# A change to a kernel

A Trainium2 kernel in raw Bass. Each change is traced through the code before it is run; then its result is given, and at the end why.

## The inputs

From the reference program:

~~~python
kernel_name = 'mk_decoder_postln_d4_seqx_r4_945b3a'
~~~

The reference program's inputs, by name, type and shape:

~~~text
x: float32 [16, 128, 256]
ctx_1024: float32 [16, 128, 256]
L0_attn_qkv_w: float32 [256, 768]
L0_attn_qkv_b: float32 [768]
L0_attn_out_w: float32 [256, 256]
L0_attn_out_b: float32 [256]
L0_attn_proj: float32 [16, 16, 64]
L0_xattn_Wq: float32 [256, 256]
L0_xattn_Wk: float32 [256, 256]
L0_xattn_Wv: float32 [256, 256]
L0_ffn_ln1_w: float32 [256]
L0_ffn_ln1_b: float32 [256]
L0_ffn_in_proj_w: float32 [768, 256]
L0_ffn_in_proj_b: float32 [768]
L0_ffn_out_proj_w: float32 [256, 256]
L0_ffn_out_proj_b: float32 [256]
L0_ffn_ln2_w: float32 [256]
L0_ffn_ln2_b: float32 [256]
L0_ffn_router_w: float32 [8, 256]
L0_ffn_w1: float32 [8, 256, 512]
L0_ffn_w2: float32 [8, 512, 256]
L1_attn_norm_w: float32 [256]
L1_attn_Wq: float32 [256, 256]
L1_attn_Wk: float32 [256, 128]
L1_attn_Wv: float32 [256, 128]
L1_attn_Wo: float32 [256, 256]
L1_attn_gate: float32 []
L1_attn_log_temperature: float32 []
L1_xattn_w: float32 [1, 1, 256]
L1_xattn_u: float32 [1, 1, 256]
L1_ffn_wr: float32 [256]
L1_ffn_br: float32 []
L1_ffn_W1: float32 [8, 256, 1024]
L1_ffn_b1: float32 [8, 1024]
L1_ffn_W2: float32 [8, 1024, 256]
L1_ffn_b2: float32 [8, 256]
L2_attn_qkv_w: float32 [256, 768]
L2_attn_c1: float32 []
L2_attn_c2: float32 []
L2_attn_conv1_w: float32 [4, 1, 3]
L2_attn_gn_g: float32 [4]
L2_attn_gn_b: float32 [4]
L2_attn_conv2_w: float32 [1, 4, 3]
L2_attn_conv2_b: float32 [1]
L2_attn_ch_w1: float32 [256, 64]
L2_attn_ch_b1: float32 [64]
L2_attn_ch_w2: float32 [64, 256]
L2_attn_ch_b2: float32 [256]
L2_attn_proj_w: float32 [256, 256]
L2_attn_proj_b: float32 [256]
L2_xattn_Wq: float32 [256, 256]
L2_xattn_bq: float32 [256]
L2_xattn_Wk: float32 [256, 256]
L2_xattn_bk: float32 [256]
L2_xattn_Wv: float32 [256, 256]
L2_xattn_bv: float32 [256]
L2_xattn_Wo: float32 [256, 256]
L2_xattn_bo: float32 [256]
L2_ffn_router_w: float32 [8, 256]
L2_ffn_router_bias: float32 [8]
L2_ffn_sw1: float32 [256, 512]
L2_ffn_sw3: float32 [256, 512]
L2_ffn_sw2: float32 [512, 256]
L2_ffn_ew1: float32 [8, 256, 256]
L2_ffn_ew2: float32 [8, 256, 256]
L3_attn_in_proj_w: float32 [1024, 256]
L3_attn_conv_w: float32 [512, 1, 4]
L3_attn_conv_b: float32 [512]
L3_attn_x_proj_w: float32 [544, 512]
L3_attn_dt_proj_w: float32 [512, 512]
L3_attn_dt_proj_b: float32 [512]
L3_attn_A_log: float32 [512, 16]
L3_attn_D: float32 [512]
L3_attn_out_proj_w: float32 [256, 512]
L3_ffn_k0: bool [512, 1024]
L3_ffn_k1: bool [1024, 1024]
L3_ffn_k2: bool [1024, 256]
L3_ffn_s0: float32 []
L3_ffn_s1: float32 []
L3_ffn_s2: float32 []
~~~

## The kernel

This version passes the check below. Parts that the changes do not touch are left out, as marked.

~~~python
from contextlib import ExitStack
import concourse.bass as bass
from concourse import mybir
F32 = mybir.dt.float32
BF16 = mybir.dt.bfloat16
I32 = mybir.dt.int32
U8 = mybir.dt.uint8
ALU = mybir.AluOpType
ACT = mybir.ActivationFunctionType
AX_X = mybir.AxisListType.X
P = 128
NB = 4
# ... lines 13 to 19 left out
EPS = 1e-5
# ... lines 21 to 23 left out
GROUPS = 4
# ... lines 25 to 31 left out
    def __init__(self, eng, sem):
        self.eng, self.sem, self.n = eng, sem, 0
# ... lines 34 to 41 left out
class Net:
    def __init__(self, nc, cx, params, cols, consts):
        self.nc, self.cx, self.params, self.cols = nc, cx, params, cols
# ... lines 45 to 52 left out
        self.var = sb("ln_var_eps", [P, NB])
        self.rvar = sb("ln_inverse_var", [P, NB])
        self.rstd = sb("ln_rstd", [P, NB])
# ... lines 56 to 65 left out
        self.before = sb("earlier_expert", [P, EXPERTS * EXPERTS])
# ... lines 67 to 71 left out
        self.w_room = [sb(f"weights{i}", [P, n]) for i, n in enumerate(cols["room"])]
# ... lines 73 to 83 left out
    def scratch(self, sub):
        return lambda name, shape, dt=F32: sub.enter_context(
            self.nc.sbuf_tensor(f"{self.stage}{self.group}_{name}", shape, dt))
    def signals(self, n):
        assert n <= 46
        return self.pool[:n]
# ... lines 90 to 94 left out
        room, at = PLACES[sub]
# ... lines 96 to 104 left out
def transposes(pe, net, src, banks, done, src_ready=None, before=0):
# ... lines 106 to 127 left out
    def __init__(self, net, signals, banks=(0, 1)):
        self.net, self.banks = net, banks
        self.var_ready, self.rstd_ready, self.x_ready, self.xT_in_psum = signals
    def run_dve(self, dve, chain, add, g=0):
        net, nc = self.net, self.net.nc
# ... lines 133 to 148 left out
        net, nc = self.net, self.net.nc
# ... lines 150 to 157 left out
        net = self.net
# ... lines 159 to 164 left out
    at = net.table_loads % 8
# ... lines 166 to 172 left out
def inverse_root_dve(net, chain, out, of, room):
    nc = net.nc
    chain(nc.vector.tensor_scalar(out.bitcast(I32), of.bitcast(I32), 1, None, ALU.logical_shift_right))
    chain(nc.vector.tensor_scalar(out.bitcast(I32), out.bitcast(I32), -1.0, FIRST_GUESS, ALU.mult, ALU.add))
    for _ in range(3):
        chain(nc.vector.tensor_tensor(room, out, out, ALU.mult))
        chain(nc.vector.scalar_tensor_tensor(out=room, in0=room, scalar=-0.5, in1=of, op0=ALU.mult, op1=ALU.mult))
        chain(nc.vector.scalar_tensor_tensor(out=out, in0=room, scalar=1.5, in1=out, op0=ALU.add, op1=ALU.mult))
class Norms:
    def __init__(self, net, sb, name, rstd_ready):
        self.net, self.rstd_ready = net, rstd_ready
        self.stats, self.mv = sb(name + "_stats", [P, SEQUENCES, 6]), sb(name + "_mean_var", [P, SEQUENCES, 2])
        self.var, self.rstd, self.room = (sb(name + n, [P, SEQUENCES]) for n in ("_var", "_rstd", "_room"))
    def take(self, chain, n, src):
        chain.step(self.net.nc.vector.bn_stats(self.stats[:, n, :], src))
    def root(self, chain, g):
        nc, of = self.net.nc, slice(NB * g, NB * (g + 1))
# ... lines 190 to 200 left out
class Heads16:
    SIDE = (5, 6, 7)
    STEPS = SEQUENCES + 5
    def __init__(self, net, sub, signals, masked, scale, first, pieces, by_act, steps=STEPS):
        self.STEPS = steps
        self.net, self.masked, self.scale, self.first, self.pieces = net, masked, scale, first, pieces
# ... lines 207 to 230 left out
    def run_pool(self):
        nc, more = self.net.nc, self.values[1]
        nc.gpsimd.memset(more[:, :, :, DH], 1.0).then_inc(self.ones_ready, 1)
        nc.gpsimd.memset(more[:, :, :, DH + 1:SLOT], 0.0).then_inc(self.ones_ready, 1)
# ... lines 235 to 254 left out
        net, done = self.net, 0
# ... lines 256 to 310 left out
    def run_act(self, act, take, rest=None):
# ... lines 312 to 335 left out
    def run_dve(self, dve, chain, take, rest, between=None):
        net, nc = self.net, self.net.nc
# ... lines 338 to 374 left out
    first = [("v", 0, 0), ("v", 0, 1)] if k == 0 else []
# ... lines 376 to 379 left out
FIRST_PIECES = [(kind, 0, m) for kind in "kq" for m in range(4)]
# ... lines 381 to 401 left out
    kind, of = (("x", g - 2), ("c", g - 1), ("y", g - 1), ("", -1))[b]
# ... lines 403 to 407 left out
    def __init__(self, net, sb):
        self.net = net
        self.decay, self.bonus = sb("decay", [P, FT]), sb("bonus", [P, FT])
        self.decays = sb("decays", [P, FT, NB * PAD])
        self.ek, self.ekv = sb("exp_k", [P, NB, PAD]), sb("exp_k_v", [P, NB, PAD])
        self.scans = sb("scans", [P, 4, NB, PAD])
        self.out = sb("quotient", [P, T])
# ... lines 415 to 462 left out
        mult = self.decays[:, n % FT, :]
# ... lines 464 to 473 left out
        nc, f, at = self.net.nc, n % FT, n - self.units[0]
# ... lines 475 to 502 left out
    def __init__(self, net, banks, signals, order, by_act):
        self.net, self.banks, self.by_act = net, banks, by_act
        self.filled, self.taken_act, self.taken_dve = signals
        self.number = {p: n for n, p in enumerate(order)}
        self.act_upto, self.dve_upto = [], []
        for p in order:
            self.act_upto.append((self.act_upto or [0])[-1] + by_act(p))
            self.dve_upto.append((self.dve_upto or [0])[-1] + (not by_act(p)))
# ... lines 511 to 524 left out
def l0_attn(net, prefetch):
# ... lines 526 to 531 left out
    STEPS = 2 * PAIRS + 7
# ... lines 533 to 538 left out
        of = (("x", (k - 8) // 2), ("y", (k - 4) // 2)) if k % 2 == 0 else (("v", k // 2 + 1), ("c", (k - 3) // 2))
# ... lines 540 to 826 left out
                def take(src, kind, g, i):
                    if kind == "k":
                        return nc.scalar.activation(heads.kT[g % 2][:, i, :], src, ACT.Relu,
                                                    bias=w["one_rows"][:, 0:1])
                    return nc.scalar.activation(heads.qT[g % 2][:, i, :], src, ACT.Relu)
# ... lines 832 to 838 left out
                def take(src, kind, g, i):
                    return nc.vector.tensor_scalar(heads.v_heads(g, i),
                                                   src.rearrange("p (b h d) -> p b h d", b=2, h=NH),
                                                   0.0, None, ALU.max)
# ... lines 843 to 884 left out
        first = [("h", 0, 0), ("h", 0, 1)] + FIRST_PIECES + [("h", 1, 0), ("h", 1, 1)]
# ... lines 886 to 892 left out
        before, after = Norms(net, sb, "h", h_root), Norms(net, sb, "x", rstd_ready)
# ... lines 894 to 942 left out
                def take(src, kind, g, i):
                    if kind == "k":
                        return nc.scalar.activation(heads.kT[g % 2][:, i, :], src, ACT.Identity,
                                                    bias=w["bk"][:, i:i + 1])
                    if kind == "q":
                        return nc.scalar.activation(heads.qT[g % 2][:, i, :], src, ACT.Identity,
                                                    bias=w["bq"][:, i:i + 1])
                    if kind == "c":
                        return nc.scalar.copy(cT[:, 0, :], src)
                    ln = "ln1" if kind == "h" else "ln2"
                    return nc.scalar.activation(net.xT_all[:, g, 0, :], src, ACT.Identity,
                                                scale=w[ln + "_w"][:, 0:1], bias=w[ln + "_b"][:, 0:1])
# ... lines 955 to 1094 left out
class Routing:
    def __init__(self, net, sb, name, top_k):
        self.net, self.top_k, self.cols = net, top_k, EXPERT_COLS[name]
        self.tiles = tile_count(top_k)
        wide = [P, SEQUENCES, EXPERTS]
        self.mask = sb("chosen_mask", wide, BF16)
        self.sofar = sb("chosen_so_far", [P, SEQUENCES + 1, EXPERTS], BF16)
        self.rank, self.gates, self.picked = (sb(n, wide) for n in ("slots", "gates", "picked"))
        self.slot = [sb(f"slot{k}", [P, SEQUENCES]) for k in range(top_k)]
        self.slot_no = [sb(f"slot_number{k}", [P, SEQUENCES], I32) for k in range(top_k)]
        self.weight = [sb(f"slot_gate{k}", [P, SEQUENCES]) for k in range(top_k)]
        self.counts, self.need, self.upto, self.part = (sb(n, [P, EXPERTS]) for n in (
            "counts", "tiles_needed", "tiles_up_to", "part"))
        self.whole = sb("whole_tiles", [P, EXPERTS], I32)
        self.past = [sb(f"past{i}", [P, self.tiles, EXPERTS], BF16) for i in range(2)]
        self.expert, self.first, self.row = (sb(n, [P, self.tiles]) for n in ("tile_expert", "tile_first", "tile_row"))
        self.table = sb("tile_table", [P, 2, self.tiles], I32)
        self.scattered = net.scattered
        self.rows_moved = net.rows_moved
        net.rows_moved += top_k
# ... lines 1115 to 1145 left out
        tt = nc.vector.tensor_tensor
# ... lines 1147 to 1160 left out
        tt = nc.vector.tensor_tensor
# ... lines 1162 to 1167 left out
    def table_dve(self, chain):
        net, nc = self.net, self.net.nc
        tt, ts = nc.vector.tensor_tensor, nc.vector.tensor_scalar
# ... lines 1171 to 1192 left out
        net, nc = self.net, self.net.nc
# ... lines 1194 to 1201 left out
class Sparse:
    XT, HIDDEN, OUT = (0, 1), (2, 3, 4, 7), (5, 6)
    def __init__(self, net, sub, name, signals, routing, n_hidden, func, rooms, scale=None, bias=False):
        top_k = routing.top_k
        self.net, self.name, self.top_k, self.n, self.func = net, name, top_k, n_hidden, func
        self.rooms, self.x_rooms, self.scale, self.bias = rooms, min(rooms, 4), scale, bias
        self.tiles = tile_count(top_k)
        (self.xT_in_psum, self.xT_ready, self.hidden_in_psum, self.hidden_ready, self.out_in_psum,
         self.out_ready) = signals[4:10]
        self.stored, self.x_loaded, self.w_loaded = signals[10:12], signals[12:16], signals[16:16 + rooms]
        self.scattered, self.gathered = net.scattered, net.gathered
        self.rows_moved = routing.rows_moved
        self.cols = EXPERT_COLS[name]
        self.slot_no, self.weight, self.table = routing.slot_no, routing.weight, routing.table
        sb = net.scratch(sub)
        self.xt = [sb(f"tile_x{i}", [P, 2, D]) for i in range(self.x_rooms)]
        room = sb("tile_weights", [P, max(rooms * self.cols, top_k * SEQUENCES * D)])
        self.w = [room[:, i * self.cols:(i + 1) * self.cols] for i in range(rooms)]
        self.rows = [tiles(room[:, k * SEQUENCES * D:(k + 1) * SEQUENCES * D], SEQUENCES) for k in range(top_k)]
        self.xT = [sb(f"tile_xT{i}", [P, FT, TILE]) for i in range(2)]
        self.hidden = [sb(f"hidden{i}", [P, n_hidden, TILE]) for i in range(2)]
        self.y = [sb(f"tile_y{i}", [P, 2, D]) for i in range(2)]
# ... lines 1224 to 1228 left out
        at = 2 * self.n * D + m
        return self.w[t % self.rooms][:, at:at + 1]
    def b2(self, t):
        at = 2 * self.n * D + self.n
# ... lines 1233 to 1235 left out
    def run_sp(self, sp, prefetch, at_tile={}):
        net = self.net
# ... lines 1238 to 1245 left out
        def load_w(t):
# ... lines 1247 to 1251 left out
            sp.dma_start(self.w[t % self.rooms],
                         net.params[self.name + "_experts"][:, bass.ds(at, self.cols)]).then_inc(
# ... lines 1254 to 1256 left out
        sp.wait_ge(self.scattered, 16 * SEQUENCES * (self.rows_moved + self.top_k))
# ... lines 1258 to 1272 left out
            engine.wait_ge(self.stored[i], 16 * ((self.tiles + 1 - i) // 2))
# ... lines 1274 to 1279 stand in the diff
                    self.rows[k][:, b, :], None, net.slots_dram,
                    bass.IndirectOffsetOnAxis(ap=self.slot_no[k][:, b:b + 1], axis=0)).then_inc(
                        self.gathered[b // NB], 16)
    def run_pe(self, pe):
        net, units = self.net, self.n // 2
        per_xT = 1 if self.scale is None else 2
# ... lines 1286 to 1324 left out
        net, units = self.net, self.n // 2
# ... lines 1326 to 1339 left out
    def run_dve(self, dve):
        net, nc = self.net, self.net.nc
# ... lines 1342 to 1354 left out
        for t in range(self.tiles):
# ... lines 1356 to 1365 left out
                ins = nc.vector.tensor_copy(self.y[t % 2][:], bank)
# ... lines 1367 to 1373 stand in the diff
                return nc.vector.tensor_tensor(net.r[:, b, :], base[:, n, :], self.rows[0][:, n, :], ALU.add)
            chain(nc.vector.scalar_tensor_tensor(
                out=net.r[:, b, :], in0=self.rows[0][:, n, :], scalar=self.weight[0][:, n:n + 1],
                in1=base[:, n, :], op0=ALU.mult, op1=ALU.add))
            return nc.vector.scalar_tensor_tensor(
                out=net.r[:, b, :], in0=self.rows[1][:, n, :], scalar=self.weight[1][:, n:n + 1],
# ... lines 1380 to 1398 stand in the diff
        take(out)
PLACES_IN_BLOCK = P // SEQUENCES
class Homes:
    def __init__(self, net):
        self.net = net
        room = net.ctx_room[1][:].rearrange("p b d -> p (b d)")
        self.slot_no = [room[:, k * SEQUENCES:(k + 1) * SEQUENCES].bitcast(I32) for k in range(2)]
        self.weight = [room[:, k * SEQUENCES:(k + 1) * SEQUENCES] for k in range(2, 4)]
        at = 4 * SEQUENCES
        self.pick_seq = room[:, at:at + SEQUENCES]
        self.keep_place = room[:, at + SEQUENCES:at + SEQUENCES + PLACES_IN_BLOCK]
        self.spread = [room[:, P * (k + 1):P * (k + 2)] for k in range(4)]
        self.numbers = room[:, 5 * P:5 * P + 2 * SEQUENCES]
# ... lines 1412 to 1435 left out
def l0_ffn_experts(net, prefetch):
    nc = net.nc
    w = net.weights("l0_ffn_experts")
    with ExitStack() as sub:
        dve_steps, spread_ready, brought = net.signals(40)[37:]
        experts = Sparse(net, sub, "l0_ffn_experts", net.signals(25), net.routing, 4, ACT.Gelu, rooms=4,
                         scale=(w["ln2_w"], w["ln2_b"]))
        homes, route = Homes(net), net.routing
# ... lines 1444 to 1447 left out
        with nc.Block() as block:
# ... lines 1449 to 1462 left out
            def _(dve):
                chain = Chain(dve, dve_steps)
                homes.spread_dve(chain, [a[:] for a in route.slot + route.weight], spread_ready)
                homes.take_dve(dve, chain, BROUGHT, brought)
                nc.vector.engine_nop().then_inc(dve_steps, 1)
                experts.run_dve(dve)
    net.homes = homes
# ... lines 1470 to 1477 stand in the diff
        self.stats = sb("turn_stats", [P, rounds, 4 * NB, 6])
        self.mv = sb("turn_mean_var", [P, rounds, 4 * NB, 2])
# ... lines 1480 to 1490 stand in the diff
    def roots(self, chain, i):
# ... lines 1492 to 1513 stand in the diff
    def scale(self, i, kind, b):
        return self.rstd[:, self.ORDER.index(i), kind.start + b:kind.start + b + 1]
    def bias(self, i, kind, b):
        return self.shift[:, self.ORDER.index(i), kind.start + b:kind.start + b + 1]
def l1_attn(net, prefetch):
# ... lines 1519 to 1521 left out
    with ExitStack() as sub:
# ... lines 1523 to 1525 left out
        length, inverse, room = (sb(n, [P, NB, 6]) for n in ("square_sum", "inverse_length", "root_room"))
# ... lines 1527 to 1536 left out
        (hT_in_psum, hT_ready, qkv_in_psum, squares_ready, reduced, v_ready, ones_ready, unit_ready, unitT_in_psum,
         unitT_ready, scores_ready, max_ready, neg_ready, negT_in_psum, negT_ready, shifted_ready, exp_ready,
         sums_ready, context_ready, cT_in_psum, cT_ready, y_ready, r_ready, rstd_ready, x1_ready, gate_ready,
         wkv_in_psum, gated, added, x2_ready, temp_ready, dve_steps, *wkv_loaded) = net.signals(36)
# ... lines 1541 to 1547 stand in the diff
        route.begin(route_signals)
        keys, octave, fl, above = (sb(n, [P, SEQUENCES]) for n in ("keys", "octave", "floor", "above"))
        whole = sb("whole", [P, SEQUENCES], I32)
        ROUNDS, COUNT = (slice(0, 4), slice(4, 8), slice(8, 16)), 7
        turns = Turns(net, sb, rstd_ready)
# ... lines 1553 to 1555 left out
        def x_of(g):
            return net.x_all[:, NB * g:NB * (g + 1), :]
        with nc.Block() as block:
# ... lines 1559 to 1567 left out
            def _(pe):
                pe.wait_ge(net.ready["l1_attn"], 16)
                def turn_x(g):
                    pe.wait_ge(arrived, NB * (g + 1))
                    if g == 1:
                        pe.wait_ge(v_ready, NB)
# ... lines 1574 to 1598 left out
                def four(u, lhs_tile, rhs_tile, mask, done, shift):
# ... lines 1600 to 1610 left out
                    for a in range(4):
                        b, i = 2 * u + a // 2, a % 2
                        for j in range(2):
                            rows = slice(HD * j, HD * (j + 1))
# ... lines 1615 to 1633 left out
                def sums(g):
# ... lines 1635 to 1637 left out
                    pe.wait_ge(v_ready, NB * following)
# ... lines 1639 to 1697 left out
            def _(act):
                def take_x(g):
                    for f in range(FT):
                        act.wait_ge(hT_in_psum, 2 * g + f + 1)
# ... lines 1702 to 1720 stand in the diff
                        nc.scalar.copy(qkT[:, k, :], net.banks[UNIT_T[k]][:]).then_inc(unitT_ready, 1)
                def exponential(g):
                    if g:
                        act.wait_ge(sums_ready, NB * g)
                    for u in range(2):
                        for j in range(2):
                            act.wait_ge(shifted_ready, 4 * g + 2 * u + j + 1)
                            nc.scalar.activation(
                                probs[:, j, 2 * u:2 * u + 2, :, :].rearrange("p b i q -> p (b i q)"),
                                net.banks[SCORES[u][j]][:], ACT.Exp, scale=temp[:, 0:1]).then_inc(exp_ready, 1)
                def take_context(g):
                    if g:
                        act.wait_ge(y_ready, NB * g)
                    for f in range(FT):
                        act.wait_ge(cT_in_psum, 2 * g + f + 1)
                        nc.scalar.activation(contextT[:, f, :], net.banks[CT[f]][:], ACT.Copy,
                                             scale=w["gate"][:, 0:1]).then_inc(cT_ready, 1)
                def normalise(g, i, kind, done):
                    turns.wait(act, i)
                    for b in range(NB):
                        nc.scalar.activation(x_of(g)[:, b, :], x_of(g)[:, b, :], ACT.Identity,
                                             scale=turns.scale(i, kind, b),
                                             bias=turns.bias(i, kind, b)).then_inc(done, 1)
                def sigmoid(g):
# ... lines 1745 to 1747 left out
                    nc.scalar.activation(gate[:], x_of(g), ACT.Sigmoid).then_inc(gate_ready, 1)
                def arrive(g):
                    normalise(g, turns.round_of_new(g), turns.NEW, arrived)
                act.wait_ge(net.ready["l1_attn"], 16)
# ... lines 1752 to 1761 stand in the diff
                        take_x(g + 1)
                        take_qkv(g + 1)
                    exponential(g)
                    if g:
                        normalise(g - 1, g, turns.LN1, x1_ready)
                    if g + 1 < GROUPS:
                        take_unit(g + 1)
                    take_context(g)
                    if g:
# ... lines 1771 to 1778 stand in the diff
                normalise(GROUPS - 1, GROUPS + 1, turns.LN2, x2_ready)
            @block.vector
            def _(dve):
                chain = Chain(dve, dve_steps)
                tt, ts, stt = nc.vector.tensor_tensor, nc.vector.tensor_scalar, nc.vector.scalar_tensor_tensor
                def arrive(g):
                    dve.wait_ge(net.x_back[1][g], 16)
                    for b in range(NB):
# ... lines 1787 to 1796 stand in the diff
                        nc.vector.reduce_sum(length[:, b, :], squares[:, b, :, :], AX_X).then_inc(reduced, 1)
                    dve.wait_ge(reduced, NB * (g + 1))
# ... lines 1799 to 1805 stand in the diff
                    for b in range(NB):
                        dve.wait_ge(v_ready, NB * g + b + 1)
# ... lines 1808 to 1810 left out
                def maxima(g):
# ... lines 1812 to 1821 left out
                    ts(mx[:], mx[:], -1.0, None, ALU.mult).then_inc(neg_ready, 1)
# ... lines 1823 to 1843 left out
                def second(g):
# ... lines 1845 to 1851 left out
                    tt(x_of(g), x_of(g), gate[:], ALU.add).then_inc(added, 1)
# ... lines 1853 to 1859 left out
                def choose(i):
# ... lines 1861 to 1868 left out
                    chain(ts(down, down, float(ROWS), None, ALU.mult))
# ... lines 1870 to 1876 left out
                    route.slots_dve(chain, ROUNDS[i])
# ... lines 1878 to 1891 stand in the diff
                        second(g - 2)
                    if g:
                        residual(g - 1)
# ... lines 1895 to 1904 stand in the diff
                        keys_of(0)
# ... lines 1906 to 1910 left out
                turns.roots(chain, GROUPS)
# ... lines 1912 to 1914 left out
                turns.roots(chain, GROUPS + 1)
# ... lines 1916 to 1921 left out
            @block.gpsimd
# ... lines 1923 to 1929 stand in the diff
    net.end_sublayer()
# ... lines 1931 to 1965 left out
def l2_attn(net, prefetch):
# ... lines 1967 to 1971 left out
    with ExitStack() as sub:
# ... lines 1973 to 1978 left out
        rows_in = sb("rows", [CT_, P + 2])
# ... lines 1980 to 1986 left out
        mean = sb("feature_sums", [P, FT, NB])
# ... lines 1988 to 1998 left out
        with nc.Block() as block:
# ... lines 2000 to 2062 left out
            def _(dve):
                chain = Chain(dve, dve_steps)
                tt, ts, stt = nc.vector.tensor_tensor, nc.vector.tensor_scalar, nc.vector.scalar_tensor_tensor
# ... lines 2066 to 2155 left out
def l2_xattn(net, prefetch):
# ... lines 2157 to 2159 left out
    with ExitStack() as sub:
# ... lines 2161 to 2168 left out
        with nc.Block() as block:
# ... lines 2170 to 2204 left out
                def take(src, kind, g, i):
                    if kind == "k":
                        return nc.scalar.activation(heads.kT[g % 2][:, i, :], src, ACT.Identity,
                                                    bias=w["bk"][:, i:i + 1])
                    if kind == "q":
                        return nc.scalar.activation(heads.qT[g % 2][:, i, :], src, ACT.Identity,
                                                    bias=w["bq"][:, i:i + 1])
                    return nc.scalar.copy(cT[:, 0, :] if kind == "c" else net.xT_all[:, g, 0, :], src)
                heads.run_act(act, take)
            @block.vector
            def _(dve):
                chain = Chain(dve, dve_steps)
                dve.wait_ge(net.ready["l2_xattn"], 16)
                def take(src, kind, g, i):
                    if kind == "v":
                        bias = w["bv"].rearrange("p (h d) -> p h d", h=NH).unsqueeze(1)
                        return nc.vector.tensor_tensor(heads.v_heads(g, i),
                                                       src.rearrange("p (b h d) -> p b h d", b=2, h=NH),
                                                       bias.broadcast_to([P, 2, NH, DH]), ALU.add)
                    if kind == "y":
                        dve.wait_ge(xb_ready, g + 1)
                        x = x_all[:, NB * g + 2 * i:NB * g + 2 * i + 2, :]
                        return nc.vector.tensor_tensor(x, x, src.rearrange("p (b d) -> p b d", b=2), ALU.add)
                    return nc.vector.tensor_copy(cT[:, 1, :] if kind == "c" else net.xT_all[:, g, 1, :], src)
# ... lines 2229 to 2251 left out
def kept_for_arrival(net):
    room = net.ctx_room[0][:].rearrange("p b d -> p (b d)")
    at = [room[:, k * SEQUENCES:(k + 1) * SEQUENCES] for k in range(4)]
    return [a.bitcast(I32) for a in at[0:2]], at[2:4]
def l2_ffn(net, prefetch):
# ... lines 2257 to 2259 left out
    with ExitStack() as sub:
# ... lines 2261 to 2268 left out
        gates, every = route.gates, slice(0, SEQUENCES)
# ... lines 2270 to 2279 left out
        with nc.Block() as block:
# ... lines 2281 to 2336 left out
            def _(dve):
                chain = Chain(dve, dve_steps)
                tt, ts = nc.vector.tensor_tensor, nc.vector.tensor_scalar
# ... lines 2340 to 2392 left out
DI, STATES, TAPS = 512, 16, 4
# ... lines 2394 to 2413 left out
class StepWeights:
    BANKS = (2, 3, 4, 7)
    def __init__(self, net, signals):
        self.net, (self.in_psum, self.steps) = net, signals
        room, at = PLACES["l3_attn"]
        w = {}
        for name, n in net.cols["l3_attn"]:
            w[name] = net.w_room[room][:, at:at + n]
            at += n
        self.rank, self.dt = tiles(w["w_rank"], DT_), tiles(w["w_dt"], DT_)
        self.taps = w["w_dt"].rearrange("p (m n) -> p m n", m=DT_ * TAPS)
        self.conv_w = w["conv_w"]
# ... lines 2426 to 2432 left out
    def run_act(self, act):
        net = self.net
# ... lines 2435 to 2437 left out
        for k in range(DT_ * TAPS):
            net.nc.scalar.activation(self.taps[:, k, :], net.ident[:], ACT.Copy,
                                     scale=self.conv_w[:, k:k + 1]).then_inc(self.steps, 1)
        act.wait_ge(self.steps, DT_ + DT_ * TAPS)
def l3_attn(net, prefetch):
# ... lines 2443 to 2448 left out
    with ExitStack() as sub:
# ... lines 2450 to 2473 left out
        arrived = net.signals(39)[38]
        weights_of_step = StepWeights(net, net.signals(41)[39:])
        base = tiles(net.xT_all[:].rearrange("p g f t -> p (g f t)"), SEQUENCES)
        def rows_of(k, n):
# ... lines 2478 to 2484 stand in the diff
            return ap.rearrange("p (b t) -> p b t", b=NB)
        def x_of(g):
            return net.x_all[:, g * NB:(g + 1) * NB, :]
        def gate_by_z(engine, wait, g, m):
            wait(z_ready, g + 1)
            wait(y_taken, DT_ * (g + 1))
            engine.tensor_tensor(u[g % 3][:, m, :], u[g % 3][:, m, :], zs[:, m, :], ALU.mult).then_inc(yz_ready, 1)
        def normalise(engine, wait, g, b):
            wait(rstd_ready, g + 1)
            engine.tensor_scalar(x_of(g)[:, b, :], net.r[:, b, :], net.mv[:, b, 0:1], net.rstd[:, b:b + 1],
# ... lines 2495 to 2497 left out
        with nc.Block() as block:
# ... lines 2499 to 2613 left out
            def _(act):
# ... lines 2615 to 2678 left out
                def decay(n):
                    g, half_, s = n // UNITS, n % UNITS // STATES, n % STATES
                    for j in range(2):
# ... lines 2682 to 2685 left out
                        nc.scalar.activation(by_seq(net.banks[DECAY[j]][:])[:, :, 1:],
                                             by_seq(dt[:, m, :])[:, :, 1:], ACT.Exp,
                                             scale=a[:, m * STATES + s:m * STATES + s + 1]).then_inc(decay_ready, 1)
# ... lines 2689 to 2763 left out
            def _(dve):
                chain = Chain(dve, dve_steps)
                tt, ts, stt = nc.vector.tensor_tensor, nc.vector.tensor_scalar, nc.vector.scalar_tensor_tensor
# ... lines 2767 to 2772 left out
                def statistics(g):
# ... lines 2774 to 2778 left out
                    nc.vector.reciprocal(net.rvar[:], net.var[:]).then_inc(var_ready, 1)
# ... lines 2780 to 2797 left out
                def arrive(g):
                    for b in range(NB):
                        n = NB * g + b
                        arrival.sum_dve(dve, chain, net.r[:, b, :], base[:, n, :], n, lambda r: chain.step(
                            nc.vector.bn_stats(net.stats[:, b, :], r)))
                    chain.settle()
                    aggregate_dve(net, chain)
                    inverse_root_dve(net, chain, net.rstd[:], net.var[:], net.rvar[:])
                    for b in range(NB):
                        ts(x_of(g)[:, b, :], net.r[:, b, :], net.mv[:, b, 0:1], net.rstd[:, b:b + 1], ALU.subtract,
                           ALU.mult).then_inc(arrived, 1)
# ... lines 2809 to 2812 left out
                for g in range(GROUPS):
                    arrive(g)
                    dve.wait_ge(arrived, NB * (g + 1))
# ... lines 2816 to 2831 left out
            def _(pool):
# ... lines 2833 to 2858 left out
                def residual(g, i):
# ... lines 2860 to 2866 stand in the diff
                    lost_part(0, m)
# ... lines 2868 to 2902 left out
            def _(sp):
                sp.wait_ge(arrived, SEQUENCES)
# ... lines 2905 to 2918 left out
def l3_xattn(net, prefetch):
    nc = net.nc
    net.stage = "l3_xattn"
    with ExitStack() as sub:
# ... lines 2923 to 2925 left out
        with nc.Block() as block:
# ... lines 2927 to 2942 left out
            def _(act):
                for b in range(NB):
                    act.wait_ge(kv_in_psum, b + 1)
                    nc.scalar.activation(kv[:, b, :, :].rearrange("p f d -> p (f d)"), net.banks[2 + b][:],
                                         ACT.Copy, scale=1.0 / P).then_inc(kv_ready, 1)
# ... lines 2948 to 2958 left out
class Parts:
    def __init__(self, room):
        self.high, self.middle, self.low = room
        self.each = room
def l3_ffn(net, prefetch):
    nc = net.nc
    w = net.weights("l3_ffn")
    with ExitStack() as sub:
        sb = net.scratch(sub)
        scale = sb("scales", [P, 2])
        room = sb("sign_weights", [P, 12288], BF16)
# ... lines 2970 to 2990 left out
        with nc.Block() as block:
# ... lines 2992 to 2998 left out
            def _(pe):
# ... lines 3000 to 3002 left out
                def first(g):
# ... lines 3004 to 3050 left out
            def _(act):
# ... lines 3052 to 3059 left out
                for n in range(LAST):
# ... lines 3061 to 3069 left out
                    nc.scalar.activation(full[n % 3][:], bank(m)[:], ACT.Relu,
                                         scale=scale[:, n // 8 % 2:n // 8 % 2 + 1]).then_inc(full_ready, 1)
# ... lines 3072 to 3076 left out
            def _(dve):
# ... lines 3078 to 3114 left out
                nc.vector.tensor_scalar(scale[:, 1:2], w["s1"], 2.0, None, ALU.mult).then_inc(scale_ready, 1)
# ... lines 3116 to 3163 left out
def decoder(nc, x, ctx, out, params, cols, consts):
    with ExitStack() as cx:
        net = Net(nc, cx, params, cols, consts)
        io_done = cx.enter_context(nc.semaphore("io_done"))
        constants_ready = cx.enter_context(nc.semaphore("constants_ready"))
        zeros_ready = cx.enter_context(nc.semaphore("zeros_ready"))
        ctxT_in_psum = cx.enter_context(nc.semaphore("ctxT_in_psum"))
        taken_act = cx.enter_context(nc.semaphore("turned_taken_by_act"))
        taken_dve = cx.enter_context(nc.semaphore("turned_taken_by_dve"))
        xT_in_psum = cx.enter_context(nc.semaphore("xT_in_psum"))
        net.ready = {s: cx.enter_context(nc.semaphore(f"{s}_weights_ready")) for s in SUBLAYERS}
        net.ctx_ready = [cx.enter_context(nc.semaphore(f"ctx{i}_ready")) for i in range(2)]
# ... lines 3176 to 3181 stand in the diff
        net.x_back = [[cx.enter_context(nc.semaphore(f"x_back{i}_group{g}")) for g in range(GROUPS)]
                      for i in range(2)]
        out_stored = cx.enter_context(nc.semaphore("out_stored"))
        between = [nc.dram_tensor(f"stream{i}", x.shape, F32).ap() for i in range(2)]
        net.wkv = nc.dram_tensor("context_quotients", [GROUPS, P, FT * T], F32).ap()
        net.c_rows = nc.dram_tensor("state_outputs", [GROUPS, STATES, T], F32).ap()
        net.slots_dram = nc.dram_tensor("expert_slots", [EXPERTS * ROWS + SPARE_ROWS, D], F32).ap()
# ... lines 3189 to 3220 left out
        net.zero_slots = zero_slots
        net.store_group, net.store_across, net.store_out = store_group, store_across, store_out
        net.load_groups = load_groups
# ... lines 3224 to 3308 left out
        def routing(scope, name, top_k):
            net.routing = Routing(net, lambda n, shape, dt=F32: scope.enter_context(
                nc.sbuf_tensor(f"{name}_route_{n}", shape, dt)), name, top_k)
        with ExitStack() as early:
            room = lambda name, shape, dt=F32: early.enter_context(nc.sbuf_tensor(name, shape, dt))
# ... lines 3314 to 3335 left out
def rows(a):
# ... lines 3337 to 3355 left out
        at = (h % 8) * DH
# ... lines 3357 to 3438 left out
        return nc.dram_tensor(name, a.shape, mybir.dt.from_np(a.dtype), kind="ExternalInput").ap()
# ... lines 3440 to 3456 left out
        "before": np.tile(np.tril(np.ones((EXPERTS, EXPERTS), np.float32), -1).reshape(1, -1), (P, 1)),
# ... lines 3458 to 3467 left out
~~~

## The check

Each version is built for the chip and then run in the instruction-level simulator with its race detector on. The run must end, and the outputs must be finite and agree with the reference within bounds. A version can fail by a data race, a semaphore race, a deadlock, NaN or inf, wrong values, a read of memory that it has not written, or a refusal by the build. The simulator fills memory that was never written with NaN and refuses most reads of bytes that still belong to an earlier tile. The race detector takes semaphore waits and drains, with what follows from them, as order. Queue order serves between TensorE's matmuls and transposes, except in the row-tile case below; on another engine it does not order a compute instruction's write after an earlier compute instruction's read, whatever the distance. It also counts as data races, when nothing orders them, two engines on one PSUM bank and 32-partition quadrant, reads included; two matmuls from different row tiles of one tiling mode into one bank and quadrant; and two Pool instructions in which different Q7 cores both read or both write the same 16 partitions, the cores being counted from each operand's start partition. A wait on an engine's compute instruction covers its earlier compute instructions. Most reads of SBUF or PSUM bytes last written under another tensor's name are refused, padding included.

## Change 1, to the kernel above

~~~diff
--- before.py
+++ after.py
@@ -1274,6 +1274,7 @@
     def run_pool(self, pool):
         net, nc = self.net, self.net.nc
         self.wait_stored(pool)
+        net.rows_landed = [n + 16 * NB * self.top_k for n in net.rows_landed]
         for b in range(SEQUENCES):
             for k in range(self.top_k):
                 nc.gpsimd.indirect_dma_start(
@@ -1367,7 +1368,7 @@
             ins.then_inc(self.out_ready, 1)
     def add(self, dve, chain, g, base):
         net, nc = self.net, self.net.nc
-        dve.wait_ge(self.gathered[g], 16 * NB * (self.rows_moved + self.top_k))
+        dve.wait_ge(self.gathered[g], net.rows_landed[g] + 16 * NB * self.top_k)
         def of(b):
             n = g * NB + b
             if self.top_k == 1:
@@ -1380,19 +1381,27 @@
                 in1=net.r[:, b, :], op0=ALU.mult, op1=ALU.add)
         return of
 class Arrival:
-    def __init__(self, net, slot_no, weight, moved, rows):
-        self.net, self.slot_no, self.weight, self.moved, self.rows = net, slot_no, weight, moved, rows
-    def run_pool(self):
+    def __init__(self, net, slot_no, weight, rows, first):
+        self.net, self.slot_no, self.weight, self.rows, self.first = net, slot_no, weight, rows, first
+        for g in range(1, GROUPS):
+            net.rows_landed[g] += 16 * NB * len(slot_no)
+        self.landed = list(net.rows_landed)
+    def run_pool(self, hold):
         net, nc = self.net, self.net.nc
         for n in range(SEQUENCES):
+            if n % NB == 0:
+                hold(n // NB)
             for k, slot_no in enumerate(self.slot_no):
                 nc.gpsimd.indirect_dma_start(
                     self.rows(k, n), None, net.slots_dram,
-                    bass.IndirectOffsetOnAxis(ap=slot_no[:, n:n + 1], axis=0)).then_inc(net.gathered[n // NB], 16)
+                    bass.IndirectOffsetOnAxis(ap=slot_no[:, n:n + 1], axis=0)).then_inc(
+                        net.gathered[n // NB] if n >= NB else self.first[n], 16)
     def sum_dve(self, dve, chain, out, base, n, take):
         stt = self.net.nc.vector.scalar_tensor_tensor
-        if n % NB == 0:
-            dve.wait_ge(self.net.gathered[n // NB], 16 * NB * (self.moved + len(self.slot_no)))
+        if n < NB:
+            dve.wait_ge(self.first[n], 16 * len(self.slot_no))
+        elif n % NB == 0:
+            dve.wait_ge(self.net.gathered[n // NB], self.landed[n // NB])
         for k, weight in enumerate(self.weight):
             chain(stt(out=out, in0=self.rows(k, n), scalar=weight[:, n:n + 1], in1=out if k else base, op0=ALU.mult,
                       op1=ALU.add))
@@ -1470,8 +1479,9 @@
     net.end_sublayer()
 Q_HEADS, KV_HEADS, HD = 4, 2, 64
 class Turns:
-    LN2, LN1, RMS, NEW = slice(0, 4), slice(4, 8), slice(8, 12), slice(12, 16)
-    ORDER = [-4, -2, -3, -1] + list(range(GROUPS + 2))
+    LN2, LN1, NEW, RMS = slice(0, 4), slice(4, 8), slice(8, 12), slice(12, 16)
+    ORDER = [-4, -3] + list(range(GROUPS + 2))
+    EPS_RMS = 1e-6
     def __init__(self, net, sb, rstd_ready):
         self.net, self.rstd_ready = net, rstd_ready
         rounds = len(self.ORDER)
@@ -1480,11 +1490,11 @@
         self.var, self.rstd, self.room, self.shift = (sb("turn_" + n, [P, rounds, 4 * NB])
                                                       for n in ("var", "rstd", "room", "shift"))
     def round_of_new(self, g):
-        return (-4, -3)[g] if g < 2 else g - 3
+        return (-4, -3)[g] if g < 2 else g - 2
     def members(self, i):
-        if i < -2:
-            return [self.NEW]
-        of = ((self.LN2, i - 2), (self.LN1, i - 1), (self.RMS, i + 2), (self.NEW, i + 3 if i >= -1 else -1))
+        if i < 0:
+            return [self.NEW, self.RMS]
+        of = ((self.LN2, i - 2), (self.LN1, i - 1), (self.NEW, i + 2), (self.RMS, i + 2))
         return [kind for kind, g in of if 0 <= g < GROUPS]
     def take(self, chain, i, kind, b, src):
         chain.step(self.net.nc.vector.bn_stats(self.stats[:, self.ORDER.index(i), kind.start + b, :], src))
@@ -1492,22 +1502,23 @@
         nc, r, members = self.net.nc, self.ORDER.index(i), self.members(i)
         tt, ts = nc.vector.tensor_tensor, nc.vector.tensor_scalar
         mean, var = self.mv[:, r, :, 0], self.mv[:, r, :, 1]
+        measured = [kind for kind in members if kind is not self.RMS]
         chain.settle()
-        for kind in members:
+        for kind in measured:
             for n in range(kind.start, kind.stop):
                 chain.step(nc.vector.bn_aggr(self.mv[:, r, n, :], self.stats[:, r, n, :]))
         chain.settle()
-        for kind in members:
-            if kind is self.RMS:
-                chain(tt(self.var[:, r, kind], mean[:, kind], mean[:, kind], ALU.mult))
-                chain(nc.vector.scalar_tensor_tensor(out=self.var[:, r, kind], in0=self.var[:, r, kind], scalar=1e-6,
-                                                     in1=var[:, kind], op0=ALU.add, op1=ALU.add))
-            else:
-                chain(ts(self.var[:, r, kind], var[:, kind], EPS, None, ALU.add))
-        of = slice(members[0].start, members[-1].stop)
-        inverse_root_dve(self.net, chain, self.rstd[:, r, of], self.var[:, r, of], self.room[:, r, of])
+        of = slice(measured[0].start, measured[-1].stop)
+        chain(ts(self.var[:, r, of], var[:, of], EPS, None, ALU.add))
+        new, rms, every = self.NEW, self.RMS, slice(members[0].start, members[-1].stop)
+        if rms in members:
+            chain(ts(self.var[:, r, rms], var[:, new], 1.0 + self.EPS_RMS, self.EPS_RMS * EPS, ALU.mult, ALU.add))
+        inverse_root_dve(self.net, chain, self.rstd[:, r, every], self.var[:, r, every], self.room[:, r, every])
         chain(nc.vector.scalar_tensor_tensor(out=self.shift[:, r, of], in0=mean[:, of], scalar=-1.0,
                                              in1=self.rstd[:, r, of], op0=ALU.mult, op1=ALU.mult))
+        if rms in members:
+            chain(tt(self.room[:, r, new], self.var[:, r, new], self.rstd[:, r, new], ALU.mult))
+            chain(tt(self.rstd[:, r, rms], self.rstd[:, r, rms], self.room[:, r, new], ALU.mult))
         nc.vector.engine_nop().then_inc(self.rstd_ready, 1)
     def wait(self, engine, i):
         engine.wait_ge(self.rstd_ready, self.ORDER.index(i) + 1)
@@ -1541,7 +1552,8 @@
         counted, counts_taken, *route_signals = net.signals(40)[36:]
         arrived = net.signals(41)[40]
         rows = [sb(f"rows{k}", [P, SEQUENCES, D]) for k in range(2)]
-        arrival = Arrival(net, net.homes.slot_no, net.homes.weight, 0, lambda k, n: rows[k][:, n, :])
+        arrival = Arrival(net, net.homes.slot_no, net.homes.weight, lambda k, n: rows[k][:, n, :],
+                          net.signals(45)[41:])
         choice = net.weights("l1_ffn")
         net.weights("l1_attn")
         route = net.routing
@@ -1702,19 +1714,20 @@
                         nc.scalar.activation(net.xT_all[:, g, f, :], net.banks[HT[f]][:], ACT.Copy,
                                              scale=w["norm_w"][:, f:f + 1]).then_inc(hT_ready, 1)
                 def take_qkv(g):
-                    turns.wait(act, g - 2)
+                    of = turns.round_of_new(g)
+                    turns.wait(act, of)
                     for b in range(NB):
                         act.wait_ge(qkv_in_psum, NB * g + b + 1)
                         if g:
                             act.wait_ge(reduced, NB * (g - 1) + b + 1)
                         nc.scalar.activation(squares[:, b, :, :].rearrange("p h d -> p (h d)"),
                                              net.banks[QKV[b]][:, 0:6 * HD], ACT.Square,
-                                             scale=turns.scale(g - 2, turns.RMS, b)).then_inc(squares_ready, 1)
+                                             scale=turns.scale(of, turns.RMS, b)).then_inc(squares_ready, 1)
                         if g >= 2 and b == 0:
                             act.wait_ge(sums_ready, NB * (g - 1))
                         nc.scalar.activation(v[g % 2][:, b, :, 0:HD],
                                              net.banks[QKV[b]][:, 6 * HD:].rearrange("p (h d) -> p h d", h=2),
-                                             ACT.Copy, scale=turns.scale(g - 2, turns.RMS, b)).then_inc(v_ready, 1)
+                                             ACT.Copy, scale=turns.scale(of, turns.RMS, b)).then_inc(v_ready, 1)
                 def take_unit(g):
                     for k in range(3):
                         act.wait_ge(unitT_in_psum, 3 * g + k + 1)
@@ -1752,10 +1765,9 @@
                 nc.scalar.activation(temp[:], w["log_temperature"], ACT.Exp).then_inc(temp_ready, 1)
                 arrive(0)
                 take_x(0)
+                take_qkv(0)
                 arrive(1)
-                take_qkv(0)
                 take_unit(0)
-                arrive(2)
                 act.wait_ge(temp_ready, 1)
                 for g in range(GROUPS):
                     if g + 1 < GROUPS:
@@ -1771,8 +1783,8 @@
                         sigmoid(g - 1)
                     if g >= 2:
                         normalise(g - 2, g, turns.LN2, x2_ready)
-                    if g == 0:
-                        arrive(3)
+                    if g + 2 < GROUPS:
+                        arrive(g + 2)
                 normalise(GROUPS - 1, GROUPS, turns.LN1, x1_ready)
                 sigmoid(GROUPS - 1)
                 normalise(GROUPS - 2, GROUPS, turns.LN2, x2_ready)
@@ -1787,10 +1799,6 @@
                         x = x_of(g)[:, b, :]
                         arrival.sum_dve(dve, chain, x, x, NB * g + b, lambda x: turns.take(
                             chain, turns.round_of_new(g), turns.NEW, b, x))
-                def mean_squares(g):
-                    dve.wait_ge(arrived, NB * (g + 1))
-                    for b in range(NB):
-                        turns.take(chain, g - 2, turns.RMS, b, x_of(g)[:, b, :])
                 def unit_length(g):
                     for b in range(NB):
                         dve.wait_ge(squares_ready, NB * g + b + 1)
@@ -1799,7 +1807,7 @@
                     flat = lambda ap: ap[:].rearrange("p b h -> p (b h)")
                     chain(ts(flat(length), flat(length), 1e-24, None, ALU.max))
                     inverse_root_dve(net, chain, flat(inverse), flat(length), flat(room))
-                    rms = turns.rstd[:, turns.ORDER.index(g - 2), turns.RMS]
+                    rms = turns.rstd[:, turns.ORDER.index(turns.round_of_new(g)), turns.RMS]
                     chain(tt(inverse[:], inverse[:], rms.unsqueeze(2).broadcast_to([P, NB, 6]), ALU.mult))
                     if g:
                         dve.wait_ge(unitT_in_psum, 3 * g)
@@ -1878,14 +1886,9 @@
                 route.clear_dve(chain)
                 arrive(0)
                 turns.roots(chain, -4)
-                mean_squares(0)
-                turns.roots(chain, -2)
                 arrive(1)
                 turns.roots(chain, -3)
                 unit_length(0)
-                arrive(2)
-                mean_squares(1)
-                turns.roots(chain, -1)
                 for g in range(GROUPS):
                     maxima(g)
                     if g >= 2:
@@ -1895,10 +1898,8 @@
                     take_max(g)
                     if g + 1 < GROUPS:
                         unit_length(g + 1)
-                    if g + 3 < GROUPS:
-                        arrive(g + 3)
                     if g + 2 < GROUPS:
-                        mean_squares(g + 2)
+                        arrive(g + 2)
                     turns.roots(chain, g)
                     if g == GROUPS - 1:
                         dve.wait_ge(net.ready["l1_ffn"], 16)
@@ -1923,7 +1924,10 @@
             def _(pool):
                 for values in v:
                     nc.gpsimd.memset(values[:, :, :, HD], 1.0).then_inc(ones_ready, 1)
-                arrival.run_pool()
+                def hold(g):
+                    if g >= 2:
+                        pool.wait_ge(arrived, NB * g)
+                arrival.run_pool(hold)
                 for of in ROUNDS:
                     pool.wait_ge(x2_ready, of.stop)
                     route.scatter_pool(pool, net.x_all, of)
@@ -2478,7 +2482,7 @@
             g, b = divmod(n, NB)
             room = ring[g][:] if k else (zs, u[2])[g // 2][:, 2 * (g % 2):2 * (g % 2) + 2, :]
             return room.rearrange("p m t -> p (m t)")[:, b * D:(b + 1) * D]
-        arrival = Arrival(net, *kept_for_arrival(net), net.rows_moved - 2, rows_of)
+        arrival = Arrival(net, *kept_for_arrival(net), rows_of, net.signals(45)[41:])
         number = {}
         rows_ = 2 * STATES
         def by_seq(ap):
@@ -2860,7 +2864,10 @@
                     pool.wait_ge(taken, number["y", g, i] + 1)
                     tt(net.r[:, 2 * i:2 * i + 2, :], net.r[:, 2 * i:2 * i + 2, :],
                        x_of(g)[:, 2 * i:2 * i + 2, :], ALU.add).then_inc(r_ready, 1)
-                arrival.run_pool()
+                def hold(g):
+                    if g >= 2:
+                        pool.wait_ge(arrived, NB * (g - 1))
+                arrival.run_pool(hold)
                 for m in range(DT_):
                     if m < 2:
                         rest(0, m)
@@ -3176,6 +3183,7 @@
         net.scattered = cx.enter_context(nc.semaphore("rows_scattered"))
         net.gathered = [cx.enter_context(nc.semaphore(f"rows_gathered{g}")) for g in range(GROUPS)]
         net.rows_moved = 0
+        net.rows_landed = [0] * GROUPS
         net.slots_zeroed = cx.enter_context(nc.semaphore("slots_zeroed"))
         x_stored = [cx.enter_context(nc.semaphore(f"x_stored{i}")) for i in range(2)]
         net.wkv_stored = cx.enter_context(nc.semaphore("wkv_stored"))
~~~

### Trace

**Step 1. The hunks.**
1. `Sparse.run_pool`: raises the host list `net.rows_landed` by 64·top_k for every group.
2. `Sparse.add`: the threshold on `gathered[g]` becomes `rows_landed[g]` plus 64·top_k.
3. `Arrival`: the first four sequences signal `first[n]`; `landed` replaces `moved`; `run_pool` takes `hold`.
4. `Turns`: slices NEW and RMS swapped, ORDER cut to 8 rounds, RMS root derived from the NEW variance.
5. l1_attn construction: pool semaphores 41..44.
6. ACT: `take_qkv` takes `round_of_new(g)`; `arrive` calls move.
7. DVE: `mean_squares` removed, `arrive` calls moved, `unit_length` index changed.
8. Pool in l1_attn: `hold` waits on `arrived`.
9. l3_attn: the same with a looser hold.
10. `net.rows_landed = [0] * GROUPS`.

**Step 2. Do the `gathered` counts agree?** In l1_attn, `Arrival.__init__` makes the list [0,128,128,128]. Groups 1..3 each receive 4 sequences × 2 DMAs × 16 = 128 on `gathered[g]`, which equals `landed[g]`. Group 0 sends nothing there. The next gatherer is `Sparse.run_pool`. The old l3 figure, `net.rows_moved - 2` moved before it, counted one such pass between the two arrivals; take its top_k as 1 (the branch `if self.top_k == 1`). `add` must then wait for [64,192,192,192], which is `rows_landed[g] + 64` if `add` is traced before `run_pool`. The l3 arrival makes the list [64,320,320,320], and real totals for groups 1..3 are 128+64+128 = 320. Both arrivals match; `add` depends on the next step.

**Step 3. Is `add` traced before `run_pool`?** If `run_pool` came first, group 0 would wait for 128 and receive 64, a hang. The l1_ffn block is left out. Printed blocks put vector before gpsimd: l1_attn has `@block.vector` and then `@block.gpsimd`, and l3_attn has dve before pool. The formula adds the pass's own share, which fits that order. This remains a risk that the printed lines do not settle.

**Step 4. `first[n]`.** For n = 0..3 each semaphore gets two DMA increments, 32, and DVE waits `16 * len(self.slot_no)` = 32. The Trainium skill says that only the full count proves landing when several DMAs share one semaphore; 32 is the full count. Indices in l1_attn: 0..35, 36..39, 40, now 41..44. In l3_attn: 38, 39..40, now 41..44. `signals(45)` meets `n <= 46`. No printed line of these sublayers shares them; the clearing in `end_sublayer` is not shown.

**Step 5. Rounds.** ORDER is [-4,-3,0,1,2,3,4,5], 8 rows. `round_of_new` gives -4, -3, 0, 1. Members:
- Rounds -4 and -3: NEW, RMS (8..16).
- Round 0: NEW and RMS of group 2.
- Round 1: LN1 of group 0, NEW and RMS of group 3 (4..16).
- Round 2: LN2 of 0, LN1 of 1 (0..8). Round 4: LN2 of 2, LN1 of 3.
- Round 5: LN2 of 3.

Each set is contiguous, so `every` and `of` cover written columns only. In round 1 `of` is 4..12 and RMS fills 12..16 before the root. RMS statistics are never aggregated, and `mean` and `var` are no longer read there. No NaN column enters.

**Step 6. Is the algebra the same?** The old value was 1/sqrt(var(x)+mean(x)²+1e-6) for the normalised x. With raw variance v, x has mean 0 and mean square v/(v+EPS). So the wanted value is sqrt(v+EPS)/sqrt(v(1+1e-6)+1e-6·EPS). The code sets var[rms] to v·(1.0+EPS_RMS)+EPS_RMS·EPS and takes its inverse root. `room[new]` becomes (v+EPS)·rstd[new] = sqrt(v+EPS), and `rstd[rms]` is multiplied by it. It agrees up to rounding. `room` is reused only after the root, with `chain` between, and the nop's increment still comes last. Operands are fp32 SBUF tiles on VectorE.

**Step 7. ACT against DVE, prologue.** DVE: arrive(0), roots(-4), arrive(1), roots(-3), unit_length(0). ACT: arrive(0), take_x(0), take_qkv(0), arrive(1), take_unit(0). take_qkv(0) waits round -4 and PE; for g = 0 it waits no `reduced`. PE's turn_x(0) needs `arrived` 4. turn_x(1) waits `v_ready` 4, so PE must have issued qkv(0) before it, and ACT supplies `v_ready` before `arrived` 8. unit_length(0) needs squares_ready from take_qkv(0). No cycle.

**Step 8. Loop trips.** g = 0: ACT does take_x(1), take_qkv(1) on round -3, exponential, take_unit(1), take_context(0), then arrive(2) on round 0. DVE does maxima, take_max, unit_length(1), arrive(2), roots(0). Pool's hold(2) needs `arrived` 8, already met by arrive(1). g = 1: take_qkv(2) waits round 0, done. DVE arrive(3) needs gathered[3] behind hold(3), `arrived` 12, which ACT gave at the end of trip 0. normalise(0) waits round 1, issued after that arrive. g = 2: take_qkv(3) uses round 1, and no arrive follows. g = 3: DVE has no arrive, and unit_length stops at group 3. The PE main loop is left out; ACT takes group g+1 on trip g, and arrive(g+1) now precedes that trip.

**Step 9. Which order went with `mean_squares`?** Its `dve.wait_ge(arrived, ...)` ordered DVE after ACT's writes of x_of(g). Later DVE uses come in residual(g) at trip g+1. unit_length(g) earlier waits `squares_ready`, 4g+b+1, incremented by ACT in take_qkv(g), which follows arrive(g) on ACT for every g: 0 and 1 in the prologue or trip 0, 2 on trip 1, 3 on trip 2. A wait on an engine's compute instruction covers its earlier compute instructions, so the order survives. ACT's in-place write of x is behind `rstd_ready`, after DVE's settled statistics.

**Step 10. Could the l3 hold block?** hold(2) waits `arrived` 4 and hold(3) waits 8, both from DVE's arrive(0) and arrive(1), whose rows Pool issues unheld. A cycle needs DVE to want later Pool work before arrive(1) is done. Lines 2816 to 2831 are left out; SP waits for all 16 arrivals, which suggests arrivals come first. The row rooms differ for each g and k, so the held gathers overwrite nothing pending. `arrived` has a single incrementing engine.

**Step 11. Weighing.** No fault follows from the printed lines. The remaining risks are the tracing order of `add` and `run_pool`, and a hang in hidden PE or l3 order. The riskiest new access is DVE's residual on x_of(g) without its direct `arrived` wait; `dve.wait_ge(squares_ready, NB * g + b + 1)` closes it. The forecast is a pass, with a hang as the likeliest alternative.

Verdict before the run: it passes the check (chance of passing: 82 in 100).

### Result

The version failed with a semaphore race.

~~~text
SemaphoreRace: Pool (I-22171) drains, which waits for semaphore $141 signal41 to reach 64, the software DGE's count for the DMAs it queued on it, but the semaphore is at 32 after being decremented or cleared without a dma_reset: on hardware Pool is still waiting (dma_reset the semaphore before clearing it).
~~~

## Trying a fix

The message is about the Pool drain I-22171: it waits for $141, signal41, to reach 64, the software DGE's count for DMAs queued on it, and the semaphore stands at 32. `net.signals(45)[41:]` hands signal41 to both arrivals as `first[0]`. Each `run_pool` puts two DMAs of 16 there, so 32 in l1_attn and 32 in l3_attn: 64 queued. A clear in between, likely in `end_sublayer`, whose body is left out, takes away l1_attn's 32 without a dma_reset. Change 1 moved group 0's gathers from `net.gathered[0]`, whose thresholds accumulate, to this reused pool. signal42 to signal44 have the same slip. The repair must give the four sequences semaphores that live as long as `gathered` and thresholds that accumulate; resetting would touch left-out clearing.

~~~diff
--- before.py
+++ after.py
@@ -1384,4 +1384,6 @@
     def __init__(self, net, slot_no, weight, rows, first):
         self.net, self.slot_no, self.weight, self.rows, self.first = net, slot_no, weight, rows, first
+        net.first_landed += 16 * len(slot_no)
+        self.first_landed = net.first_landed
         for g in range(1, GROUPS):
             net.rows_landed[g] += 16 * NB * len(slot_no)
@@ -1400,5 +1402,5 @@
         stt = self.net.nc.vector.scalar_tensor_tensor
         if n < NB:
-            dve.wait_ge(self.first[n], 16 * len(self.slot_no))
+            dve.wait_ge(self.first[n], self.first_landed)
         elif n % NB == 0:
             dve.wait_ge(self.net.gathered[n // NB], self.landed[n // NB])
@@ -1554,5 +1556,5 @@
         rows = [sb(f"rows{k}", [P, SEQUENCES, D]) for k in range(2)]
         arrival = Arrival(net, net.homes.slot_no, net.homes.weight, lambda k, n: rows[k][:, n, :],
-                          net.signals(45)[41:])
+                          net.first_rows)
         choice = net.weights("l1_ffn")
         net.weights("l1_attn")
@@ -2483,5 +2485,5 @@
             room = ring[g][:] if k else (zs, u[2])[g // 2][:, 2 * (g % 2):2 * (g % 2) + 2, :]
             return room.rearrange("p m t -> p (m t)")[:, b * D:(b + 1) * D]
-        arrival = Arrival(net, *kept_for_arrival(net), rows_of, net.signals(45)[41:])
+        arrival = Arrival(net, *kept_for_arrival(net), rows_of, net.first_rows)
         number = {}
         rows_ = 2 * STATES
@@ -3185,4 +3187,6 @@
         net.rows_moved = 0
         net.rows_landed = [0] * GROUPS
+        net.first_rows = [cx.enter_context(nc.semaphore(f"first_rows{b}")) for b in range(NB)]
+        net.first_landed = 0
         net.slots_zeroed = cx.enter_context(nc.semaphore("slots_zeroed"))
         x_stored = [cx.enter_context(nc.semaphore(f"x_stored{i}")) for i in range(2)]
~~~

The four new semaphores are entered in `cx` beside `gathered`, so no sublayer should clear them. DVE waits for 32 in l1_attn and 64 in l3_attn, and the drain's count of 64 equals the value reached. The new cost is four more hardware semaphores, whose total the printed lines do not give. The l3 count shows that the run got past l1_ffn; a fault later in l3 could still have been hidden. A pass is likely. Chance of passing: 85 in 100.

The patched version passed the check.

The run confirms that semaphores outside the pool, with thresholds of 32 and then 64, cure the fault; the patched version was not run on a chip. Apart from which semaphores serve as `first` and the value that DVE waits for on them, change 1 stays, the separate waits for the first four sequences included, and no order is added. The price is four more semaphores. That `end_sublayer` does the clearing stays the try's guess at left-out lines.

## Why change 1 failed

The deciding rule comes from the message: the software DGE's count of the DMAs queued on a semaphore survives a clear without `dma_reset`, so value and count part. DVE's own wait for 32 is not the fault. Before change 1 these gathers all went to `net.gathered`, with thresholds that only grow.

By the message a chip would still be waiting in the drain. The Trainium skill's DMA page says to dedicate a DMA semaphore and that it must be 0 at its first DMA use. That fits; what is said here of the drain rests on the message.

The trace in hindsight. Step 4 went wrong. It checked each sublayer's indices only against that sublayer's own, and closed with "the clearing in `end_sublayer` is not shown". Its sentence "No printed line of these sublayers shares them" is false across the two sublayers: it had itself listed 41..44 for both. Step 11 then left these semaphores out of its remaining risks, called DVE's residual the riskiest new access, and wrongly forecast a pass. The trace in effect assumed that a cleared pool semaphore serves a Pool-issued DMA as it serves a compute instruction.

Printed code showed the danger. `return self.pool[:n]` hands out the same objects, and sublayers wait on pool semaphores from a zero start, `NB * (g + 1)` on `arrived` among them, which points to a clear in between. The DMA semaphores in the same Pool loop, `net.gathered`, were instead made once in `decoder` and given cumulative thresholds. Moving group 0's gathers from one kind to the other deserved its own question. Step 4 also took the skill's full-count rule as enough, though that rule is about when data has landed.

Step 3's possible hang over the tracing order of `add` is not a fault: the patched version keeps those lines and passes. Step 10's worry about the hold in l3_attn is settled in the same way.

To carry over. When a change moves Pool-issued DMAs onto a semaphore from a pool that is cleared without a `dma_reset` and reused between stages, add up the DMA increments over all stages and compare them with the value that the semaphore reaches after the clear. The message names one way out, a `dma_reset` before the clear. Here a semaphore that is never cleared, with a cumulative threshold, kept the two equal.
